# A change to a kernel

A Trainium2 kernel in raw Bass. Each change is traced through the code before it is run; then its result is given, and at the end why.

## The inputs

From the reference program:

~~~python
kernel_name = 'mk_seq_preln_d1_jaxref_r8_6383b8'
~~~

The reference program's inputs, by name, type and shape:

~~~text
L0_attn_x: float32 [8, 512, 128]
L0_attn_Wq: float32 [128, 128]
L0_attn_bq: float32 [128]
L0_attn_Wk: float32 [128, 128]
L0_attn_bk: float32 [128]
L0_attn_Wv: float32 [128, 128]
L0_attn_bv: float32 [128]
L0_attn_q_scale: float32 [8]
L0_attn_q_bias: float32 [8]
L0_attn_k_scale: float32 [8]
L0_attn_k_bias: float32 [8]
L0_attn_v_scale: float32 [8]
L0_attn_v_bias: float32 [8]
L0_attn_Wo: float32 [128, 128]
L0_attn_bo: float32 [128]
L0_ffn_w_gate: int32 [384, 128]
L0_ffn_w_up: int32 [384, 128]
L0_ffn_w_down: int32 [128, 384]
~~~

## The kernel

This version passes the check below. Parts that the changes do not touch are left out, as marked.

~~~python
import numpy as np
import concourse.bass as bass
from concourse import mybir
from contextlib import ExitStack
F32 = mybir.dt.float32
BF16 = mybir.dt.bfloat16
I32 = mybir.dt.int32
ALU = mybir.AluOpType
ACT = mybir.ActivationFunctionType
AX = mybir.AxisListType
B, S, D = 8, 512, 128
NH, HD = 16, 8
HID = 384
P = 128
NT = S // P
NF = HID // P
NG = 4
NU = NG * NT
PAIRS = NH // 2
STRIP = 32
HC = HD + 1
NO = 2
PART_ROWS = 6 * HD
SHIFT_ROWS = 2
ROWS = PART_ROWS + SHIFT_ROWS
HALF = 64
LN_EPS, HEAD_EPS = 1e-5, 1e-6
W_SCALE = float(np.float32(1.0 / 127.0))
SCORE_BOUND = 60.0
RSQRT_SEED = float(0x5F3759DF)
PLACES = [[(0, 0, 1, 3), (1, 0, 3, 2), (1, 5, 1, 1)], [(0, 3, 1, 2), (1, 1, 3, 2)], [(0, 5, 1, 1), (1, 2, 1, 1)]]
WARM_UP = 10
STACK_DMAS = 2 * 2
PART_DMAS = sum(len(p) for p in PLACES)
SIDE = {1: ["a_xT"], 2: ["b_OT1", "a_q"], 3: ["b_onT", "a_k"], 4: ["b_Wo", "a_v"], 5: ["a_var"],
        6: ["b_x2T"], 7: ["b_g0"], 8: ["a_rq", "a_rk"], 9: ["b_u0", "b_g1"], 10: ["b_u1", "c_OT0"],
        11: ["b_g2", "b_u2"], 13: ["b_d0"], 14: ["b_d1"]}
BANK = {"a_xT": 0, "b_OT1": 1, "a_q": 2, "b_onT": 0, "a_k": 1, "b_Wo": 2, "a_v": 0, "a_var": 1,
        "b_x2T": 2, "b_g0": 0, "a_rq": 1, "a_rk": 2, "b_u0": 1, "b_g1": 2, "b_u1": 0, "c_OT0": 1, "b_g2": 2,
        "b_u2": 0, "b_d0": 1}
SIDE_ORDER = [p for u in range(NU) for p in SIDE.get(u, []) if p != "b_d1"]
PHASE_PIECES = {
    "before": ["a_xT", "a_v", "a_q", "a_k", "a_var", "a_rq", "a_rk"],
    "first": [p for p in SIDE_ORDER if p[0] != "b"],
    "loop": SIDE_ORDER,
    "last": [p for p in SIDE_ORDER if p[0] != "a"],
    "after": [p for p in SIDE_ORDER if p[0] == "b"],
}
def sequence_of(piece, i):
    return {"a": i + 1, "b": i - 1, "c": i}[piece[0]]
def occupants_before(phase, i, piece):
    def same_bank(p):
        return BANK[p] == BANK[piece]
    own = [p for p in PHASE_PIECES[phase] if same_bank(p)]
    k = own.index(piece)
    if k:
        return [(own[k - 1], sequence_of(own[k - 1], i))]
    before = {"before": [], "first": ["before"], "loop": ["first", "loop"], "last": ["loop"], "after": ["last"]}
    lasts = {[p for p in PHASE_PIECES[ph] if same_bank(p)][-1] for ph in before[phase]}
    return [(p, sequence_of(p, i - 1)) for p in sorted(lasts)]
def at_least(eng, sem, value):
    if not (isinstance(value, int) and value <= 0):
        eng.wait_ge(sem, value)
def wait_apart(eng, sem, value, passed):
    at_least(eng, sem, value)
    eng.sem_inc(passed, 1)
def build(nc, x_d, Wq_d, bq_d, Wk_d, bk_d, Wv_d, bv_d, qs_d, qb_d, ks_d, kb_d, vs_d, vb_d, Wo_d, bo_d,
          wg_d, wu_d, wd_d, parts_d, maxes_d, out_d):
    ctx = ExitStack()
    with ctx:
        def sb(name, shape, dt=F32):
            return ctx.enter_context(nc.sbuf_tensor(name, shape, dt))
        def ps(name, shape, dt=F32):
            return ctx.enter_context(nc.psum_tensor(name, shape, dt))
        def sem(name):
            return ctx.enter_context(nc.semaphore(name))
# ... lines 77 to 91 left out
        wg_i = sb("wg_i", [P, NF, D], I32)
        wu_i = sb("wu_i", [P, NF, D], I32)
        wd_i = sb("wd_i", [P, NF, D], I32)
# ... lines 95 to 97 left out
        wgT = sb("wgT", [P, NF, P])
        wuT = sb("wuT", [P, NF, P])
        wdT = sb("wdT", [P, NF, P])
# ... lines 101 to 131 left out
        on = sb("on", [P, NT, D])
# ... lines 133 to 138 left out
        x2 = sb("x2", [P, NT, D])
# ... lines 140 to 144 left out
        x2T = sb("x2T", [P, S])
        th = sb("th", [P, NF, S])
        ga = sb("ga", [P, NF, S])
        hT = sb("hT", [P, NF, S])
        y = sb("y", [P, NT, D])
        scores = ps("scores", [P, 4, S])
        oacc = ps("oacc", [P, S])
        side = ps("side", [P, 3, S])
        w_loaded = sem("w_loaded")
        bias_loaded = sem("bias_loaded")
        prm_loaded = sem("prm_loaded")
        wi_loaded = sem("wi_loaded")
# ... lines 157 to 162 left out
        out_stored = sem("out_stored")
# ... lines 164 to 195 left out
        qksq_done = sem("qksq_done")
# ... lines 197 to 201 left out
        r_filled = sem("r_filled")
# ... lines 203 to 229 left out
        x2T_filled = sem("x2T_filled")
        x2T_done = sem("x2T_done")
        g_filled = sem("g_filled")
        u_filled = sem("u_filled")
        tanh_done = sem("tanh_done")
        ga_done = sem("ga_done")
        h_done = sem("h_done")
        d_filled = sem("d_filled")
        y_done = sem("y_done")
        read_out = {"xT": (xnT_done, 1, 0), "q": (qkc_done, 2, 0), "k": (qkc_done, 2, 1), "v": (vc_done, 1, 0),
                    "var": (hv_done, 2, 0), "rq": (qkn_done, 2, 0), "rk": (qkn_done, 2, 1),
                    "onT": (onT_done, 1, 0), "Wo": (x2_done, 1, 0), "x2T": (x2T_done, 1, 0), "d0": (y_done, 1, 0)}
        read_out.update({f"OT{o}": (on_done, NO, o) for o in range(NO)})
        read_out.update({f"g{j}": (ga_done, NF, j) for j in range(NF)})
        read_out.update({f"u{j}": (h_done, NF, j) for j in range(NF)})
        x_t = x_d.rearrange("b (p t) d -> b p t d", t=NT)
        out_t = out_d.rearrange("b (p t) d -> b p t d", t=NT)
        head_vec = [qs_d, qb_d, ks_d, kb_d, vs_d, vb_d]
        N_W, N_AUX = 3 + 1, 6 + 2
        block = ctx.enter_context(nc.Block())
        @block.sync
        def _(sp):
            def load_x(b):
                if not (isinstance(b, int) and b == 0):
                    wait_apart(sp, xn_done, NT * b, passed)
                sp.dma_start(x_in[:, :, :], x_t[b, :, :, :]).then_inc(x_loaded, 16)
            def store_parts(b):
                if not (isinstance(b, int) and b == 0):
                    wait_apart(sp, stackB_loaded, 16 * STACK_DMAS * b, passed)
                for part, places in enumerate(PLACES):
                    wait_apart(sp, part_done, 3 * b + part + 1, passed)
                    for which, slot, step, n in places:
                        src = parts[:, part:part + 1, which, :]
                        sp.dma_start(parts_d[which, :, slot:slot + step * (n - 1) + 1:step, :],
                                     src if n == 1 else src.broadcast_to((P, n, S))).then_inc(parts_stored, 16)
            def load_stack(b, half, loaded):
                wait_apart(sp, parts_stored, 16 * PART_DMAS * (b + 1), passed)
                if not (isinstance(b, int) and b == 0):
                    wait_apart(sp, qk_done, 2 * NU * b - (NU if half == 0 else 0), passed)
                for parity in range(2):
                    for which, stack in ((0, qst[:, :, parity, :]), (1, kst[:, :, :])):
                        r0 = HALF * parity
                        src = parts_d[which].rearrange("(c z d) r s -> z (d r) c s", z=2, d=HD)[parity]
                        sp.dma_start(stack[r0:r0 + PART_ROWS, 4 * half:4 * half + 4, :],
                                     src[:, 4 * half:4 * half + 4, :]).then_inc(loaded, 16)
            def load_res(b):
                wait_apart(sp, xbo_done, b, passed)
                sp.dma_start(x_res[:, :, :], x_t[b, :, :, :]).then_inc(xres_loaded, 16)
            def store_out(b):
                wait_apart(sp, y_done, b + 1, passed)
                sp.dma_start(out_t[b, :, :, :], y[:, :, :]).then_inc(out_stored, 16)
            def shift_rows(i):
                sp.wait_ge(mx_parts, 2 * (i + 1))
                for part, src in enumerate((mx_hi, mx_lo)):
                    sp.dma_start(maxes_d[part].rearrange("h t p -> (h t) p"), src[:, :])\
                      .then_inc(maxes_stored, 16)
                sp.wait_ge(maxes_stored, 32 * (i + 1))
                for parity in range(2):
                    r0 = HALF * parity + PART_ROWS
                    sp.dma_start(qst[r0:r0 + 2, :, parity, :],
                                 maxes_d.rearrange("r (c z) t p -> z r c (t p)", z=2)[parity])\
                      .then_inc(shift_loaded, 16)
            load_x(0)
            for k, src in enumerate(head_vec[:4]):
                sp.dma_start(prm[:, k, :], src.rearrange("(a n) -> a n", a=1)).then_inc(prm_loaded, 16)
            for k, src in enumerate(head_vec):
                sp.dma_start(affine[:, k:k + 1],
                             src.rearrange("(a d b) -> a d b", a=1, b=1).broadcast_to((NH, HD, 1)))\
                  .then_inc(aux_loaded, 16)
            for dst, src in ((wg_i, wg_d.rearrange("(j p) d -> p j d", p=P)),
                             (wu_i, wu_d.rearrange("(j p) d -> p j d", p=P)),
                             (wd_i, wd_d.rearrange("p (j h) -> p j h", j=NF))):
                sp.dma_start(dst[:, :, :], src).then_inc(wi_loaded, 16)
            sp.dma_start(wo_raw[:, :], Wo_d).then_inc(aux_loaded, 16)
            sp.dma_start(bo_row[:, :], bo_d.rearrange("(a n) -> a n", a=1).broadcast_to((P, D)))\
              .then_inc(aux_loaded, 16)
            load_x(1)
            load_res(0)
            sp.wait_ge(stacks_init, 2)
            store_parts(0)
            load_stack(0, 0, stackA_loaded)
            sp.wait_ge(flag_ready, 1)
            needs_max = sp.value_load(flag[0:1, 0:1], min_val=0, max_val=1)
            def turn(i, phase):
                load_stack(i, 1, stackB_loaded)
                with sp.If(needs_max > 0):
                    shift_rows(i)
                if not (isinstance(i, int) and i + 2 >= B):
                    load_x(i + 2)
                if phase in ("first", "loop"):
                    store_parts(i + 1)
                    load_stack(i + 1, 0, stackA_loaded)
                if phase in ("loop", "last"):
                    load_res(i)
                    store_out(i - 1)
# ... lines 325 to 330 left out
            store_out(B - 1)
            sp.wait_ge(out_stored, 16 * B)
            sp.wait_ge(parts_stored, 16 * PART_DMAS * B)
            with sp.If(needs_max > 0):
                sp.wait_ge(maxes_stored, 32 * B)
        @block.gpsimd
        def _(pool):
            pool.memset(ident[:, :], 0.0).then_inc(filled, 1)
            pool.memset(group8[:, :], 1.0 / HD).then_inc(filled, 1)
            pool.memset(neg_half[:, :], -0.5).then_inc(filled, 1)
            pool.wait_ge(filled, 3)
            pool.affine_select(out=ident[:, :], in_=ident[:, :], compare_op=ALU.not_equal, fill=1.0, base=0,
                               pattern=[[-1, P]], channel_multiplier=1).then_inc(filled, 1)
            blocks = group8[:, :].rearrange("p (h d) -> p h d", d=HD)
            pool.affine_select(out=blocks, in_=blocks, compare_op=ALU.is_ge, fill=0.0, base=0,
                               pattern=[[-HD, NH], [0, HD]], channel_multiplier=1).then_inc(filled, 1)
            pool.wait_ge(filled, 5)
            pool.affine_select(out=blocks, in_=blocks, compare_op=ALU.is_ge, fill=0.0, base=HD - 1,
                               pattern=[[HD, NH], [0, HD]], channel_multiplier=-1).then_inc(filled, 1)
            pool.wait_ge(filled, 6)
            pool.tensor_tensor(out=center[:, :], in0=ident[:, :], in1=group8[:, :], op=ALU.subtract)\
                .then_inc(consts, 1)
            def norm_power(b, mv, ve, rs, mv_done, ve_done, rs_done):
                wait_apart(pool, mv_done, NT * (b + 1), passed)
                pool.tensor_scalar(ve[:, :], mv[:, :, 1], LN_EPS, None, ALU.add).then_inc(ve_done, 1)
                pool.wait_ge(ve_done, b + 1)
                pool.tensor_tensor(out=rs[:, :], in0=ve[:, :], in1=neg_half[:, :], op=ALU.pow).then_inc(rs_done, 1)
            def v_squares(b):
                pool.wait_ge(vc_done, b + 1)
                pool.tensor_tensor(out=v_sq[:, :, :], in0=v_c[:, :, :], in1=v_c[:, :, :], op=ALU.mult)\
                    .then_inc(vsq_done, 1)
            def residual(b):
                pool.wait_ge(xres_loaded, 16 * (b + 1))
                at_least(pool, x2_done, b)
                pool.tensor_tensor(out=x_bo[:, :, :], in0=x_res[:, :, :],
                                   in1=bo2_row[:, :].unsqueeze(1).broadcast_to((P, NT, D)), op=ALU.add)\
                    .then_inc(xbo_done, 1)
            norm_power(0, mv1, ve1, rs1, mv1_done, ve1_done, rs1_done)
            pool.memset(vaug[:, :, :, :], 0.0).then_inc(filled, 1)
            pool.wait_ge(filled, 7)
            for k in range(2):
                ones = vaug[:, :, :, HC * k + HD].rearrange("p t (o k j) -> p k (t o) j", k=2, j=NG)[:, k, :, :]
                pool.memset(ones, 1.0).then_inc(consts, 1)
            pool.memset(qst[:, :, :, :].bitcast(I32), 0).then_inc(stacks_init, 1)
            pool.memset(kst[:, :, :], 1.0).then_inc(stacks_init, 1)
            v_squares(0)
            pool.wait_ge(bo2_done, 1)
            def turn(i, phase):
                if phase in ("first", "loop"):
                    norm_power(i + 1, mv1, ve1, rs1, mv1_done, ve1_done, rs1_done)
                if phase != "first":
                    residual(i - 1)
                if phase != "first":
                    norm_power(i - 1, mv2, ve2, rs2, mv2_done, ve2_done, rs2_done)
                if phase in ("first", "loop"):
                    v_squares(i + 1)
            turn(0, "first")
            turn(1, "loop")
            with pool.Fori(2, B - 1) as i:
                turn(i, "loop")
            turn(B - 1, "last")
            residual(B - 1)
            norm_power(B - 1, mv2, ve2, rs2, mv2_done, ve2_done, rs2_done)
        @block.scalar
        def _(act):
            for k, src in enumerate((Wq_d, Wk_d, Wv_d)):
                act.dma_start(wraw[:, k, :], src).then_inc(w_loaded, 16)
            act.dma_start(wraw[:, 3, :], bv_d.rearrange("(a n) -> a n", a=1).broadcast_to((P, D)))\
               .then_inc(w_loaded, 16)
            for k, src in enumerate((bq_d, bk_d)):
                act.dma_start(bias_col[:, k:k + 1], src.rearrange("(p a) -> p a", a=1)).then_inc(bias_loaded, 16)
            act.wait_ge(wi_loaded, 48)
            for dst, src, factor in ((wg_f, wg_i, W_SCALE), (wu_f, wu_i, W_SCALE), (wd_f, wd_i, W_SCALE / 2)):
                act.activation(dst[:, :, :], src[:, :, :], ACT.Copy, scale=factor).then_inc(ints_floated, 1)
            def tanh(b, j, bank):
                act.wait_ge(g_filled, NF * b + j + 1)
                act.activation(th[:, j, :], side[:, bank, :], ACT.Tanh, scale=0.5).then_inc(tanh_done, 1)
            def copy_o(b, o):
                act.wait_ge(pv_done, NU * b + NU // NO * (o + 1))
                at_least(act, OT_filled, NO * b + o)
                act.activation(osb[:, :], oacc[:, :], ACT.Copy).then_inc(osb_done, 1)
            def squares(b):
                for w in range(2):
                    act.wait_ge(qkc_done, 2 * b + w + 1)
                    act.activation(qk_sq[:, w, :], qk_c[:, w, :], ACT.Square).then_inc(qksq_done, 1)
            squares(0)
            for m, wT in enumerate((wgT, wuT, wdT)):
                act.wait_ge(wT_filled, m + 1)
                act.activation(wT[:, :, :], scores[:, m, 0:NF * P].rearrange("p (j d) -> p j d", j=NF), ACT.Copy)\
                   .then_inc(wT_copied, 1)
            SQUARES_AT = 4
            TANH_AT = {7: 0, 9: 1, 11: 2}
            def turn(i, phase):
                for u in range(NU):
                    kt = u % NT
                    at_least(act, pv_done, NU * i + u - NT + 1)
                    for c in range(2):
                        act.wait_ge(qk_done, 2 * NU * i + 2 * u + c + 1)
                        act.activation(probs[:, kt, 2 * c:2 * c + 2, :], scores[:, 2 * c:2 * c + 2, :], ACT.Exp)\
                           .then_inc(exp_done, 1)
                        if c == 0 and u == 1 and phase != "first":
                            copy_o(i - 1, 1)
                        if c == 0 and u == NU // NO + 1:
                            copy_o(i, 0)
                    if phase in ("first", "loop") and u == SQUARES_AT:
                        squares(i + 1)
                    if phase != "first" and u in TANH_AT:
                        j = TANH_AT[u]
                        tanh(i - 1, j, BANK[f"b_g{j}"])
            turn(0, "first")
            turn(1, "loop")
            with act.Fori(2, B - 1) as i:
                turn(i, "loop")
            turn(B - 1, "last")
            copy_o(B - 1, 1)
            for j in range(NF):
                tanh(B - 1, j, BANK[f"b_g{j}"])
        @block.tensor
        def _(pe):
            pe.wait_ge(filled, 4)
            for _ in range(WARM_UP):
                pe.matmul(scores[:, 3, 0:P], ident[:, :], ident[:, :], start=True, stop=True)
            pe.wait_ge(consts, 1)
            pe.wait_ge(bias_loaded, 32)
            for k in range(2):
                last = pe.matmul(scores[:, 0, k:k + 1], center[:, :], bias_col[:, k:k + 1], start=True, stop=True)
            last.then_inc(bias_filled, 1)
            def prepare_later_weights():
                pe.wait_ge(small_done, 3)
                pe.matmul(scores[:, 3, 0:D], vb_rep[:, :], wo_raw[:, :], start=True, stop=True).then_inc(bo2_filled, 1)
                pe.wait_ge(bias_centred, 1)
                for m, w in enumerate((wg_f, wu_f, wd_f)):
                    pe.wait_ge(ints_floated, m + 1)
                    for j in range(NF):
                        last = pe.transpose(scores[:, m, j * P:(j + 1) * P], w[:, j, :], ident[:, :])
                    last.then_inc(wT_filled, 1)
            def bank_free(phase, i, piece):
                for p, b in occupants_before(phase, i, piece):
                    done, per_sequence, place = read_out[p[2:]]
                    at_least(pe, done, per_sequence * b + place + 1)
                return side[:, BANK[piece], :]
            def transposes(dst, src):
                for t in range(NT):
                    last = pe.transpose(dst[:, t * P:(t + 1) * P], src(t), ident[:, :])
                return last
            def piece(name, phase, i):
                what = name[2:]
                b = sequence_of(name, i)
                if name != "b_d1":
                    bank = bank_free(phase, i, name)
                else:
                    bank = side[:, BANK["b_d0"], :]
                if what == "xT":
                    pe.wait_ge(xn_done, NT * (b + 1))
                    transposes(bank, lambda t: xn[:, t, :]).then_inc(xT_filled, 1)
                elif what in ("q", "k"):
                    pe.wait_ge(xnT_done, b + 1)
                    w = 0 if what == "q" else 1
                    pe.matmul(bank, wqkv[:, w, :], xnT[:, :], start=True, stop=True)\
                      .then_inc(q_filled if what == "q" else k_filled, 1)
                elif what == "v":
                    pe.wait_ge(xnT_done, b + 1)
                    for t in range(NT):
                        last = pe.matmul(bank[:, t * D:(t + 1) * D], xnT[:, t * P:(t + 1) * P], wqkv[:, 2, :],
                                         start=True, stop=True)
                    last.then_inc(v_filled, 1)
                elif what == "var":
                    pe.wait_ge(qksq_done, 2 * (b + 1))
                    for w in range(2):
                        for t in range(NT):
                            o = (w * NT + t) * NH
                            last = pe.matmul(bank[:, o:o + NH], qk_sq[:, w, t * P:(t + 1) * P],
                                             group8[:, 0:P:HD], start=True, stop=True)
                    last.then_inc(var_filled, 1)
                elif what in ("rq", "rk"):
                    pe.wait_ge(rsqrt_done, 2 * (b + 1))
                    w = 0 if what == "rq" else 1
                    transposes(bank, lambda t: hyx[:, w, t, :, :])\
                        .then_inc(r_filled, 1)
                elif what[:2] == "OT":
                    pe.wait_ge(osb_done, NO * b + int(what[2]) + 1)
                    transposes(bank, lambda t: osb[:, t * P:(t + 1) * P]).then_inc(OT_filled, 1)
                elif what == "onT":
                    pe.wait_ge(on_done, NO * (b + 1))
                    transposes(bank, lambda t: on[:, t, :]).then_inc(onT_filled, 1)
                elif what == "Wo":
                    pe.wait_ge(onT_done, b + 1)
                    for t in range(NT):
                        last = pe.matmul(bank[:, t * D:(t + 1) * D], onT[:, t * P:(t + 1) * P], wo[:, :],
                                         start=True, stop=True)
                    last.then_inc(Wo_filled, 1)
                elif what == "x2T":
                    pe.wait_ge(x2n_done, NT * (b + 1))
                    transposes(bank, lambda t: x2n[:, t, :]).then_inc(x2T_filled, 1)
                elif what[0] in "gu":
                    j = int(what[1])
                    pe.wait_ge(x2T_done, b + 1)
                    pe.matmul(bank, (wgT if what[0] == "g" else wuT)[:, j, :], x2T[:, :], start=True, stop=True)\
                      .then_inc(g_filled if what[0] == "g" else u_filled, 1)
                else:
                    pe.wait_ge(h_done, NF * (b + 1))
                    half = int(what[1])
                    for t in (2 * half, 2 * half + 1):
                        for j in range(NF):
                            last = pe.matmul(bank[:, t * D:(t + 1) * D], hT[:, j, t * P:(t + 1) * P], wdT[:, j, :],
                                             start=(j == 0), stop=(j == NF - 1))
                    if half == 1:
                        last.then_inc(d_filled, 1)
            def scores_of(i, u, c):
                g, kt = u // NT, u % NT
                at_least(pe, exp_done, 2 * NU * i + 2 * u + c - 1)
                pair = 2 * g + c
                for parity in range(2):
                    last = pe.matmul(scores[:, 2 * c + parity, :], kst[:, pair, kt * P:(kt + 1) * P],
                                     qst[:, pair, parity, :], start=True, stop=True)
                last.then_inc(qk_done, 1)
            def times_v(i, n):
                g, kt = (n % NU) // NT, n % NT
                at_least(pe, exp_done, 2 * NU * i + 2 * n + 2)
                if n % NU in (0, NU // 2):
                    pe.wait_ge(vaugA_done if n % NU == 0 else vaugB_done, i + 1)
                first, last_of_half = n % (NU // NO) == 0, n % (NU // NO) == NU // NO - 1
                if first:
                    at_least(pe, osb_done, NO * i + g // 2)
                for j in range(NG):
                    last = pe.matmul(oacc[STRIP * j:STRIP * (j + 1), :], vaug[:, kt, NG * g + j, :],
                                     probs[:, kt, j, :], start=first, stop=last_of_half)
                last.then_inc(pv_done, 1)
            def row_max_scores(i):
                for h in range(NH):
                    parity, pair = h % 2, h // 2
                    r = slice(HALF * parity, HALF * parity + PART_ROWS)
                    for t in range(NT):
                        n = NT * h + t
                        at_least(pe, mx_taken, NH * NT * i + n - 3 if n >= 4 else NH * NT * i)
                        pe.matmul(scores[:, n % 4, :], qst[r, pair, parity, t * P:(t + 1) * P], kst[r, pair, :],
                                  start=True, stop=True).then_inc(mx_filled, 1)
                wait_apart(pe, mx_taken, NH * NT * (i + 1), passed)
                pe.transpose(scores[0:NH * NT, 0, 0:P], mx[:, :, :], ident[:, :]).then_inc(mxT_filled, 1)
                pe.wait_ge(shift_loaded, 32 * (i + 1))
            for name in PHASE_PIECES["before"]:
                if name == "a_v":
                    pe.wait_ge(w_centred, 1)
                if name == "a_rq":
                    prepare_later_weights()
                piece(name, "before", -1)
            pe.wait_ge(wT_copied, 3)
            pe.wait_ge(bo2_done, 1)
            pe.wait_ge(flag_ready, 1)
            needs_max = pe.value_load(flag[0:1, 0:1], min_val=0, max_val=1)
            def turn(i, phase):
                pe.wait_ge(stackA_loaded, 16 * STACK_DMAS * (i + 1))
                with pe.If(needs_max > 0):
                    pe.wait_ge(stackB_loaded, 16 * STACK_DMAS * (i + 1))
                    at_least(pe, exp_done, 2 * NU * i)
                    row_max_scores(i)
                for u in range(NU):
                    if u == NU // 2:
                        pe.wait_ge(stackB_loaded, 16 * STACK_DMAS * (i + 1))
                    todo = [p for p in SIDE.get(u, []) if p == "b_d1" and phase != "first" or p in PHASE_PIECES[phase]]
                    scores_of(i, u, 0)
                    if u >= 2 or phase != "first":
                        times_v(i, u - 2)
                    scores_of(i, u, 1)
                    for name in todo:
                        piece(name, phase, i)
            turn(0, "first")
            turn(1, "loop")
            with pe.Fori(2, B - 1) as i:
                turn(i, "loop")
            turn(B - 1, "last")
            times_v(B, -2)
            times_v(B, -1)
            for name in PHASE_PIECES["after"]:
                piece(name, "after", B)
                if name == "b_d0":
                    piece("b_d1", "after", B)
        @block.vector
        def _(dve):
            def centre_weights():
                dve.wait_ge(w_loaded, 16 * N_W)
                heads = wraw[:, :, :].rearrange("p k (h d) -> p (k h) d", d=HD)
                dve.reduce_sum(head_sum[:, :], heads, AX.X).then_inc(head_sums_done, 1)
                dve.wait_ge(head_sums_done, 1)
                dve.scalar_tensor_tensor(out=wqkv[:, :, :].rearrange("p k (h d) -> p (k h) d", d=HD),
                                         in0=head_sum[:, :].unsqueeze(2).broadcast_to((P, 4 * NH, HD)),
                                         scalar=-1.0 / HD, in1=heads, op0=ALU.mult, op1=ALU.add).then_inc(w_centred, 1)
            def centre_biases():
                dve.wait_ge(bias_filled, 1)
                dve.tensor_copy(bias_cen[:, :], scores[:, 0, 0:2]).then_inc(bias_centred, 1)
            def prepare_small():
                dve.wait_ge(aux_loaded, 16 * N_AUX)
                dve.tensor_scalar(q_aff[:, :], affine[:, 0:2], HD ** -0.5, None, ALU.mult).then_inc(small_done, 1)
                dve.tensor_copy(vb_rep[:, :], affine[:, 5:6].broadcast_to((P, P))).then_inc(small_done, 1)
                dve.tensor_scalar(wo[:, :], wo_raw[:, :], affine[:, 4:5], None, ALU.mult).then_inc(small_done, 1)
            def output_bias():
                dve.wait_ge(bo2_filled, 1)
                dve.tensor_tensor(out=bo2_row[:, :], in0=scores[:, 3, 0:D], in1=bo_row[:, :], op=ALU.add)\
                   .then_inc(bo2_done, 1)
            def score_bound():
                steps = [0]
                def link(ins):
                    steps[0] += 1
                    ins.then_inc(bound_step, 1)
                    dve.wait_ge(bound_step, steps[0])
                dve.wait_ge(prm_loaded, 64)
                link(dve.tensor_tensor(out=prm2[:, :, :], in0=prm[:, :, :], in1=prm[:, :, :], op=ALU.mult))
                link(dve.reduce_max(bnd[:, 0:2], prm2[:, 0:4:2, :], AX.X))
                link(dve.reduce_sum(bnd[:, 2:4], prm2[:, 1:4:2, :], AX.X))
                link(dve.scalar_tensor_tensor(out=bnd[:, 4:6], in0=bnd[:, 0:2], scalar=float(HD), in1=bnd[:, 2:4],
                                              op0=ALU.mult, op1=ALU.add))
                link(dve.tensor_tensor(out=bnd[:, 6:7], in0=bnd[:, 4:5], in1=bnd[:, 5:6], op=ALU.mult))
                link(dve.tensor_scalar(bnd[:, 7:8], bnd[:, 6:7], SCORE_BOUND ** 2 * HD / 4, -1.0, ALU.is_le, ALU.mult))
                dve.tensor_scalar(flag[:, :], bnd[:, 7:8], 1.0, None, ALU.add).then_inc(flag_ready, 1)
            def norm_stats(b, src, stats, mv, src_ready, stats_done, mv_done):
                src_ready()
                for t in range(NT):
                    dve.bn_stats(stats[:, t, :], src[:, t, :]).then_inc(stats_done, 1)
                for t in range(NT):
                    wait_apart(dve, stats_done, NT * b + t + 1, passed)
                    dve.bn_aggr(mv[:, t, :], stats[:, t, :]).then_inc(mv_done, 1)
            def norm_apply(b, src, dst, mv, rs, rs_done, done):
                dve.wait_ge(rs_done, b + 1)
                for t in range(NT):
                    dve.tensor_scalar(dst[:, t, :], src[:, t, :], mv[:, t, 0:1], rs[:, t:t + 1],
                                      ALU.subtract, ALU.mult).then_inc(done, 1)
            def ln1_stats(b):
                norm_stats(b, x_in, stats1, mv1, lambda: dve.wait_ge(x_loaded, 16 * (b + 1)), stats1_done, mv1_done)
            def ln1_apply(b):
                norm_apply(b, x_in, xn, mv1, rs1, rs1_done, xn_done)
            def copy_xT(b):
                dve.wait_ge(xT_filled, b + 1)
                dve.tensor_copy(xnT[:, :], side[:, BANK["a_xT"], :])\
                   .then_inc(xnT_done, 1)
            def centred(b, w):
                name, sem_f = (("a_q", q_filled), ("a_k", k_filled))[w]
                dve.wait_ge(sem_f, b + 1)
                dve.tensor_scalar(qk_c[:, w, :], side[:, BANK[name], :], bias_cen[:, w:w + 1], None, ALU.add)\
                   .then_inc(qkc_done, 1)
            def centred_v(b):
                dve.wait_ge(v_filled, b + 1)
                at_least(dve, vaugB_done, b)
                dve.tensor_tensor(out=v_c[:, :, :],
                                  in0=side[:, BANK["a_v"], :].rearrange("p (t d) -> p t d", t=NT),
                                  in1=wqkv[:, 3, :].unsqueeze(1).broadcast_to((P, NT, D)), op=ALU.add)\
                   .then_inc(vc_done, 1)
            def variances(b):
                dve.wait_ge(vsq_done, b + 1)
                dve.reduce_sum(v_sum[:, :], v_sq[:, :, :].rearrange("p t (h d) -> p (t h) d", d=HD), AX.X)\
                   .then_inc(vsum_done, 1)
                dve.wait_ge(var_filled, b + 1)
                dve.tensor_scalar(hv[:, 0:2, :, :].rearrange("p w t h -> p (w t h)"),
                                  side[:, BANK["a_var"], 0:2 * NT * NH], HEAD_EPS, None, ALU.add)\
                   .then_inc(hv_done, 1)
                dve.wait_ge(vsum_done, b + 1)
                dve.tensor_scalar(hv[:, 2, :, :].rearrange("p t h -> p (t h)"), v_sum[:, :], 1.0 / HD, HEAD_EPS,
                                  ALU.mult, ALU.add).then_inc(hv_done, 1)
                dve.wait_ge(hv_done, 2 * (b + 1))
                dve.tensor_scalar(hy[:, :, :, :].bitcast(I32), hv[:, :, :, :].bitcast(I32), -0.5, RSQRT_SEED,
                                  ALU.mult, ALU.add).then_inc(seed_done, 1)
                dve.wait_ge(seed_done, b + 1)
                newton_step(b, 0)
            v_all, y_all, t_all = (z[:, :, :, :].rearrange("p w t h -> p (w t h)") for z in (hv, hy, ht))
            def newton_step(b, k):
                def step(ins, n):
                    ins.then_inc(newton, 1)
                    dve.wait_ge(newton, 8 * b + 3 * k + n)
                step(dve.tensor_tensor(out=t_all, in0=y_all, in1=y_all, op=ALU.mult), 1)
                step(dve.scalar_tensor_tensor(out=t_all, in0=t_all, scalar=-0.5, in1=v_all,
                                              op0=ALU.mult, op1=ALU.mult), 2)
                if k < 2:
                    step(dve.scalar_tensor_tensor(out=y_all, in0=t_all, scalar=1.5, in1=y_all,
                                                  op0=ALU.add, op1=ALU.mult), 3)
            def rsqrt_end(b):
                newton_step(b, 1)
                newton_step(b, 2)
                nqk = 2 * NT * NH
                dve.scalar_tensor_tensor(out=hyx[:, :, :, :, :].rearrange("p w t h d -> p (w t h) d"),
                                         in0=t_all[:, 0:nqk].unsqueeze(2).broadcast_to((P, nqk, HD)), scalar=1.5,
                                         in1=y_all[:, 0:nqk].unsqueeze(2).broadcast_to((P, nqk, HD)),
                                         op0=ALU.add, op1=ALU.mult).then_inc(rsqrt_done, 1)
                dve.scalar_tensor_tensor(out=y_all[:, nqk:], in0=t_all[:, nqk:], scalar=1.5, in1=y_all[:, nqk:],
                                         op0=ALU.add, op1=ALU.mult).then_inc(rsqrt_done, 1)
            def normed(b):
                dve.wait_ge(r_filled, 2 * (b + 1))
                for w, name in enumerate(("a_rq", "a_rk")):
                    dve.tensor_tensor(out=qk_n[:, w, :], in0=side[:, BANK[name], :], in1=qk_c[:, w, :], op=ALU.mult)\
                       .then_inc(qkn_done, 1)
                for w in range(2):
                    sc, bi = ((q_aff[:, 0:1], q_aff[:, 1:2]), (affine[:, 2:3], affine[:, 3:4]))[w]
                    dve.wait_ge(qkn_done, 2 * b + w + 1)
                    dve.tensor_scalar(qk_f[:, w, :], qk_n[:, w, :], sc, bi, ALU.mult, ALU.add).then_inc(qkf_done, 1)
                at_least(dve, parts_stored, 16 * PART_DMAS * b)
                dve.wait_ge(qkf_done, 2 * (b + 1))
                dve.tensor_copy(parts[:, 0, :, :], qk_f[:, :, :]).then_inc(part_done, 1)
                dve.wait_ge(part_done, 3 * b + 1)
                dve.tensor_tensor(out=qk_r[:, :, :], in0=qk_f[:, :, :], in1=parts[:, 0, :, :], op=ALU.subtract)\
                   .then_inc(rest_done, 1)
            def lower_parts(b):
                dve.wait_ge(rest_done, b + 1)
                dve.tensor_copy(parts[:, 1, :, :], qk_r[:, :, :]).then_inc(part_done, 1)
                dve.wait_ge(part_done, 3 * b + 2)
                dve.tensor_tensor(out=parts[:, 2, :, :], in0=qk_r[:, :, :], in1=parts[:, 1, :, :], op=ALU.subtract)\
                   .then_inc(part_done, 1)
            def fill_v(b, half):
                at_least(dve, pv_done, NU * b - (NU // 2 if half == 0 else 0))
                if half == 0:
                    dve.wait_ge(rsqrt_done, 2 * (b + 1))
                for k in range(2):
                    hs = slice(NG * (2 * half + k), NG * (2 * half + k + 1))
                    v = v_c[:, :, :].rearrange("p t (h d) -> p t h d", d=HD)[:, :, hs, :]
                    last = dve.tensor_tensor(out=vaug[:, :, hs, HC * k:HC * k + HD], in0=v,
                                             in1=hy[:, 2, :, hs].unsqueeze(3).broadcast_to((P, NT, NG, HD)),
                                             op=ALU.mult)
                last.then_inc(vaugA_done if half == 0 else vaugB_done, 1)
            def divide(b, half):
                o = side[:, BANK[("c_OT0", "b_OT1")[half]], :].rearrange("p (t j x) -> p t j x", t=NT, j=NG)
                dve.wait_ge(OT_filled, NO * b + half + 1)
                if half == 0:
# ... lines 750 to 755 left out
                for k in range(2):
                    h0 = NG * (2 * half + k)
                    last = dve.tensor_tensor(
                        out=on[:, :, h0 * HD:(h0 + NG) * HD].rearrange("p t (j d) -> p t j d", d=HD),
                        in0=o[:, :, :, HC * k:HC * k + HD],
                        in1=rinv[:, k, :, :].unsqueeze(3).broadcast_to((P, NT, NG, HD)), op=ALU.mult)
                last.then_inc(on_done, 1)
            def copy_onT(b):
                dve.wait_ge(onT_filled, b + 1)
                dve.tensor_copy(onT[:, :], side[:, BANK["b_onT"], :])\
                   .then_inc(onT_done, 1)
            def ln2_stats(b):
                dve.wait_ge(Wo_filled, b + 1)
                dve.wait_ge(xbo_done, b + 1)
                dve.tensor_tensor(out=x2[:, :, :], in0=side[:, BANK["b_Wo"], :].rearrange("p (t d) -> p t d", t=NT),
                                  in1=x_bo[:, :, :], op=ALU.add).then_inc(x2_done, 1)
                norm_stats(b, x2, stats2, mv2, lambda: dve.wait_ge(x2_done, b + 1), stats2_done, mv2_done)
            def ln2_apply(b):
                norm_apply(b, x2, x2n, mv2, rs2, rs2_done, x2n_done)
            def copy_x2T(b):
                dve.wait_ge(x2T_filled, b + 1)
                dve.tensor_copy(x2T[:, :], side[:, BANK["b_x2T"], :])\
                   .then_inc(x2T_done, 1)
            def silu_up(b, j):
                dve.wait_ge(tanh_done, NF * b + j + 1)
                dve.scalar_tensor_tensor(out=ga[:, j, :], in0=th[:, j, :], scalar=1.0, in1=side[:, BANK[f"b_g{j}"], :],
                                         op0=ALU.add, op1=ALU.mult)\
                   .then_inc(ga_done, 1)
                dve.wait_ge(u_filled, NF * b + j + 1)
                dve.wait_ge(ga_done, NF * b + j + 1)
                dve.tensor_tensor(out=hT[:, j, :], in0=side[:, BANK[f"b_u{j}"], :], in1=ga[:, j, :], op=ALU.mult)\
                   .then_inc(h_done, 1)
            def result(b):
                dve.wait_ge(d_filled, b + 1)
                at_least(dve, out_stored, 16 * b)
                dve.tensor_tensor(out=y[:, :, :], in0=side[:, BANK["b_d0"], :].rearrange("p (t d) -> p t d", t=NT),
                                  in1=x2[:, :, :], op=ALU.add).then_inc(y_done, 1)
            def row_maxima(i):
                for n in range(NH * NT):
                    dve.wait_ge(mx_filled, NH * NT * i + n + 1)
                    dve.tensor_reduce(out=mx[:, n // NT, n % NT:n % NT + 1], in_=scores[:, n % 4, :], axis=AX.X,
                                      op=ALU.max, negate=True).then_inc(mx_taken, 1)
                dve.wait_ge(mxT_filled, i + 1)
                at_least(dve, maxes_stored, 32 * i)
                dve.tensor_copy(mx_hi[:, :], scores[0:NH * NT, 0, 0:P]).then_inc(mx_parts, 1)
                dve.wait_ge(mx_parts, 2 * i + 1)
                dve.tensor_tensor(out=mx_lo[:, :], in0=scores[0:NH * NT, 0, 0:P], in1=mx_hi[:, :], op=ALU.subtract)\
                   .then_inc(mx_parts, 1)
            ln1_stats(0)
            centre_weights()
            ln1_apply(0)
            copy_xT(0)
            centre_biases()
            score_bound()
            centred_v(0)
            prepare_small()
            dve.wait_ge(bias_centred, 1)
            centred(0, 0)
            centred(0, 1)
            variances(0)
            output_bias()
            rsqrt_end(0)
            dve.wait_ge(small_done, 3)
            normed(0)
            lower_parts(0)
            dve.wait_ge(consts, 3)
            fill_v(0, 0)
            dve.wait_ge(flag_ready, 1)
            needs_max = dve.value_load(flag[0:1, 0:1], min_val=0, max_val=1)
            def turn(i, phase):
                ahead = phase in ("first", "loop")
                behind = phase != "first"
                with dve.If(needs_max > 0):
                    row_maxima(i)
                if ahead:
                    ln1_stats(i + 1)
                    ln1_apply(i + 1)
                    copy_xT(i + 1)
                fill_v(i, 1)
                if behind:
                    divide(i - 1, 1)
                if ahead:
                    centred(i + 1, 0)
                if behind:
                    copy_onT(i - 1)
                if ahead:
                    centred(i + 1, 1)
                if behind:
                    ln2_stats(i - 1)
                if ahead:
                    centred_v(i + 1)
                if behind:
                    ln2_apply(i - 1)
                if ahead:
                    variances(i + 1)
                if behind:
                    copy_x2T(i - 1)
                if ahead:
                    rsqrt_end(i + 1)
                    normed(i + 1)
                if behind:
                    silu_up(i - 1, 0)
                if ahead:
                    lower_parts(i + 1)
                if behind:
                    silu_up(i - 1, 1)
                divide(i, 0)
                if ahead:
                    fill_v(i + 1, 0)
                if behind:
                    silu_up(i - 1, 2)
                    result(i - 1)
            turn(0, "first")
            turn(1, "loop")
            with dve.Fori(2, B - 1) as i:
                turn(i, "loop")
            turn(B - 1, "last")
            divide(B - 1, 1)
            copy_onT(B - 1)
            ln2_stats(B - 1)
            ln2_apply(B - 1)
            copy_x2T(B - 1)
            for j in range(NF):
                silu_up(B - 1, j)
            result(B - 1)
INPUTS = ["L0_attn_x", "L0_attn_Wq", "L0_attn_bq", "L0_attn_Wk", "L0_attn_bk", "L0_attn_Wv", "L0_attn_bv",
          "L0_attn_q_scale", "L0_attn_q_bias", "L0_attn_k_scale", "L0_attn_k_bias", "L0_attn_v_scale",
          "L0_attn_v_bias", "L0_attn_Wo", "L0_attn_bo", "L0_ffn_w_gate", "L0_ffn_w_up", "L0_ffn_w_down"]
def kernel(**inputs):
    from concourse import bacc
    from concourse.bass_utils import run_bass_kernel_spmd
    nc = bacc.Bacc("TRN2", target_bir_lowering=False, num_devices=1)
    arrays, args = {}, []
    for name in INPUTS:
        a = np.ascontiguousarray(inputs[name])
        arrays["in_" + name] = a
        args.append(nc.dram_tensor("in_" + name, a.shape, mybir.dt.from_np(a.dtype), kind="ExternalInput").ap())
    parts = nc.dram_tensor("parts_dram", (2, P, 6, S), BF16, kind="Internal").ap()
    maxes = nc.dram_tensor("maxes_dram", (2, NH, NT, P), BF16, kind="Internal").ap()
    out = nc.dram_tensor("out_dram", (B, S, D), F32, kind="ExternalOutput").ap()
# ... lines 896 to 899 left out
~~~

## The check

Each version is built for the chip and then run in the instruction-level simulator with its race detector on. The run must end, and the outputs must be finite and agree with the reference within bounds. A version can fail by a data race, a semaphore race, a deadlock, NaN or inf, wrong values, a read of memory that it has not written, or a refusal by the build. The simulator fills memory that was never written with NaN and refuses most reads of bytes that still belong to an earlier tile.

## Change 1, to the kernel above

~~~diff
--- before.py
+++ after.py
@@ -44,7 +44,7 @@
     "first": [p for p in SIDE_ORDER if p[0] != "b"],
     "loop": SIDE_ORDER,
     "last": [p for p in SIDE_ORDER if p[0] != "a"],
-    "after": [p for p in SIDE_ORDER if p[0] == "b"],
+    "after": ["b_OT1", "b_onT", "b_Wo", "b_x2T"],
 }
 def sequence_of(piece, i):
     return {"a": i + 1, "b": i - 1, "c": i}[piece[0]]
@@ -246,6 +246,9 @@
         out_t = out_d.rearrange("b (p t) d -> b p t d", t=NT)
         head_vec = [qs_d, qb_d, ks_d, kb_d, vs_d, vb_d]
         N_W, N_AUX = 3 + 1, 6 + 2
+        last_gates = [scores[:, j, :] for j in range(NF)]
+        last_ups = [scores[:, 3, :], side[:, BANK["b_onT"], :], side[:, BANK["b_OT1"], :]]
+        last_downs = [oacc[:, 0:D], side[:, BANK["b_x2T"], 0:D], scores[:, 0, 0:D], scores[:, 1, 0:D]]
         block = ctx.enter_context(nc.Block())
         @block.sync
         def _(sp):
@@ -290,16 +293,17 @@
                                  maxes_d.rearrange("r (c z) t p -> z r c (t p)", z=2)[parity])\
                       .then_inc(shift_loaded, 16)
             load_x(0)
+            sp.wait_ge(w_loaded, 16 * N_W)
+            for dst, src in ((wg_i, wg_d.rearrange("(j p) d -> p j d", p=P)),
+                             (wu_i, wu_d.rearrange("(j p) d -> p j d", p=P)),
+                             (wd_i, wd_d.rearrange("p (j h) -> p j h", j=NF))):
+                sp.dma_start(dst[:, :, :], src).then_inc(wi_loaded, 16)
             for k, src in enumerate(head_vec[:4]):
                 sp.dma_start(prm[:, k, :], src.rearrange("(a n) -> a n", a=1)).then_inc(prm_loaded, 16)
             for k, src in enumerate(head_vec):
                 sp.dma_start(affine[:, k:k + 1],
                              src.rearrange("(a d b) -> a d b", a=1, b=1).broadcast_to((NH, HD, 1)))\
                   .then_inc(aux_loaded, 16)
-            for dst, src in ((wg_i, wg_d.rearrange("(j p) d -> p j d", p=P)),
-                             (wu_i, wu_d.rearrange("(j p) d -> p j d", p=P)),
-                             (wd_i, wd_d.rearrange("p (j h) -> p j h", j=NF))):
-                sp.dma_start(dst[:, :, :], src).then_inc(wi_loaded, 16)
             sp.dma_start(wo_raw[:, :], Wo_d).then_inc(aux_loaded, 16)
             sp.dma_start(bo_row[:, :], bo_d.rearrange("(a n) -> a n", a=1).broadcast_to((P, D)))\
               .then_inc(aux_loaded, 16)
@@ -402,9 +406,9 @@
             act.wait_ge(wi_loaded, 48)
             for dst, src, factor in ((wg_f, wg_i, W_SCALE), (wu_f, wu_i, W_SCALE), (wd_f, wd_i, W_SCALE / 2)):
                 act.activation(dst[:, :, :], src[:, :, :], ACT.Copy, scale=factor).then_inc(ints_floated, 1)
-            def tanh(b, j, bank):
+            def tanh(b, j, gate):
                 act.wait_ge(g_filled, NF * b + j + 1)
-                act.activation(th[:, j, :], side[:, bank, :], ACT.Tanh, scale=0.5).then_inc(tanh_done, 1)
+                act.activation(th[:, j, :], gate, ACT.Tanh, scale=0.5).then_inc(tanh_done, 1)
             def copy_o(b, o):
                 act.wait_ge(pv_done, NU * b + NU // NO * (o + 1))
                 at_least(act, OT_filled, NO * b + o)
@@ -436,7 +440,7 @@
                         squares(i + 1)
                     if phase != "first" and u in TANH_AT:
                         j = TANH_AT[u]
-                        tanh(i - 1, j, BANK[f"b_g{j}"])
+                        tanh(i - 1, j, side[:, BANK[f"b_g{j}"], :])
             turn(0, "first")
             turn(1, "loop")
             with act.Fori(2, B - 1) as i:
@@ -444,7 +448,7 @@
             turn(B - 1, "last")
             copy_o(B - 1, 1)
             for j in range(NF):
-                tanh(B - 1, j, BANK[f"b_g{j}"])
+                tanh(B - 1, j, last_gates[j])
         @block.tensor
         def _(pe):
             pe.wait_ge(filled, 4)
@@ -495,8 +499,8 @@
                                          start=True, stop=True)
                     last.then_inc(v_filled, 1)
                 elif what == "var":
-                    pe.wait_ge(qksq_done, 2 * (b + 1))
                     for w in range(2):
+                        pe.wait_ge(qksq_done, 2 * b + w + 1)
                         for t in range(NT):
                             o = (w * NT + t) * NH
                             last = pe.matmul(bank[:, o:o + NH], qk_sq[:, w, t * P:(t + 1) * P],
@@ -603,8 +607,17 @@
             times_v(B, -1)
             for name in PHASE_PIECES["after"]:
                 piece(name, "after", B)
-                if name == "b_d0":
-                    piece("b_d1", "after", B)
+            pe.wait_ge(x2T_done, B)
+            for banks, w, done in ((last_gates, wgT, g_filled), (last_ups, wuT, u_filled)):
+                for j in range(NF):
+                    pe.matmul(banks[j], w[:, j, :], x2T[:, :], start=True, stop=True).then_inc(done, 1)
+            for j in range(NF):
+                pe.wait_ge(h_done, NF * (B - 1) + j + 1)
+                for t in range(NT):
+                    down = pe.matmul(last_downs[t], hT[:, j, t * P:(t + 1) * P], wdT[:, j, :],
+                                     start=(j == 0), stop=(j == NF - 1))
+                    if j == NF - 1:
+                        down.then_inc(d_filled, 1)
         @block.vector
         def _(dve):
             def centre_weights():
@@ -712,8 +725,8 @@
                 dve.scalar_tensor_tensor(out=y_all[:, nqk:], in0=t_all[:, nqk:], scalar=1.5, in1=y_all[:, nqk:],
                                          op0=ALU.add, op1=ALU.mult).then_inc(rsqrt_done, 1)
             def normed(b):
-                dve.wait_ge(r_filled, 2 * (b + 1))
                 for w, name in enumerate(("a_rq", "a_rk")):
+                    dve.wait_ge(r_filled, 2 * b + w + 1)
                     dve.tensor_tensor(out=qk_n[:, w, :], in0=side[:, BANK[name], :], in1=qk_c[:, w, :], op=ALU.mult)\
                        .then_inc(qkn_done, 1)
                 for w in range(2):
@@ -776,15 +789,19 @@
                 dve.wait_ge(x2T_filled, b + 1)
                 dve.tensor_copy(x2T[:, :], side[:, BANK["b_x2T"], :])\
                    .then_inc(x2T_done, 1)
-            def silu_up(b, j):
+            def silu(b, j, gate):
                 dve.wait_ge(tanh_done, NF * b + j + 1)
-                dve.scalar_tensor_tensor(out=ga[:, j, :], in0=th[:, j, :], scalar=1.0, in1=side[:, BANK[f"b_g{j}"], :],
+                dve.scalar_tensor_tensor(out=ga[:, j, :], in0=th[:, j, :], scalar=1.0, in1=gate,
                                          op0=ALU.add, op1=ALU.mult)\
                    .then_inc(ga_done, 1)
+            def times_up(b, j, up):
                 dve.wait_ge(u_filled, NF * b + j + 1)
                 dve.wait_ge(ga_done, NF * b + j + 1)
-                dve.tensor_tensor(out=hT[:, j, :], in0=side[:, BANK[f"b_u{j}"], :], in1=ga[:, j, :], op=ALU.mult)\
+                dve.tensor_tensor(out=hT[:, j, :], in0=up, in1=ga[:, j, :], op=ALU.mult)\
                    .then_inc(h_done, 1)
+            def silu_up(b, j):
+                silu(b, j, side[:, BANK[f"b_g{j}"], :])
+                times_up(b, j, side[:, BANK[f"b_u{j}"], :])
             def result(b):
                 dve.wait_ge(d_filled, b + 1)
                 at_least(dve, out_stored, 16 * b)
@@ -802,19 +819,19 @@
                 dve.tensor_tensor(out=mx_lo[:, :], in0=scores[0:NH * NT, 0, 0:P], in1=mx_hi[:, :], op=ALU.subtract)\
                    .then_inc(mx_parts, 1)
             ln1_stats(0)
+            ln1_apply(0)
             centre_weights()
-            ln1_apply(0)
             copy_xT(0)
             centre_biases()
-            score_bound()
             centred_v(0)
-            prepare_small()
             dve.wait_ge(bias_centred, 1)
             centred(0, 0)
             centred(0, 1)
             variances(0)
+            prepare_small()
+            rsqrt_end(0)
+            score_bound()
             output_bias()
-            rsqrt_end(0)
             dve.wait_ge(small_done, 3)
             normed(0)
             lower_parts(0)
@@ -876,8 +893,14 @@
             ln2_apply(B - 1)
             copy_x2T(B - 1)
             for j in range(NF):
-                silu_up(B - 1, j)
-            result(B - 1)
+                silu(B - 1, j, last_gates[j])
+            for j in range(NF):
+                times_up(B - 1, j, last_ups[j])
+            dve.wait_ge(out_stored, 16 * (B - 1))
+            for t in range(NT):
+                dve.wait_ge(d_filled, B + t)
+                last = dve.tensor_tensor(out=y[:, t, :], in0=last_downs[t], in1=x2[:, t, :], op=ALU.add)
+            last.then_inc(y_done, 1)
 INPUTS = ["L0_attn_x", "L0_attn_Wq", "L0_attn_bq", "L0_attn_Wk", "L0_attn_bk", "L0_attn_Wv", "L0_attn_bv",
           "L0_attn_q_scale", "L0_attn_q_bias", "L0_attn_k_scale", "L0_attn_k_bias", "L0_attn_v_scale",
           "L0_attn_v_bias", "L0_attn_Wo", "L0_attn_bo", "L0_ffn_w_gate", "L0_ffn_w_up", "L0_ffn_w_down"]
~~~

### Trace

**Step 1. The hunks in order.**
- `PHASE_PIECES["after"]` shrinks to b_OT1, b_onT, b_Wo, b_x2T.
- New names: `last_gates` = scores banks 0, 1, 2. `last_ups` = scores 3, side 0, side 1. `last_downs` = oacc, side 2, scores 0, scores 1 (first 128 columns).
- SP: waits `w_loaded` 64, then issues the three integer weight loads ahead of the parameter loads.
- ACT: `tanh` takes an access pattern; the final calls use `last_gates`.
- PE `var`: waits `qksq_done` per w.
- PE tail: three gates, three ups, then downs with j outermost; `d_filled` rises four times.
- DVE `normed`: waits `r_filled` per w.
- DVE: `silu_up` is split into `silu` and `times_up`.
- DVE prologue: reordered around ln1_apply, centre_weights, score_bound, prepare_small, rsqrt_end.
- DVE tail: all silus, all times_up, then four additions into y.

**Step 2. SP wait against ACT.** `w_loaded` gets 3 + 1 DMAs of 16, so 64, exactly 16 * N_W. ACT issues these before its first wait, `wi_loaded` 48. SP then supplies 3 * 16 = 48. Could each wait on the other? No: the four ACT DMAs depend on nothing. Totals on `prm_loaded` (64) and `aux_loaded` (128) are unchanged.

**Step 3. DVE prologue order.** `ln1_apply(0)` needs `rs1_done` 1 from the pool, whose `norm_power(0)` needs only `mv1_done` 4 and its own constants. `centre_weights` is no part of that chain, so moving it later holds nothing back. PE waits `w_centred` before a_v, the first user of wqkv; a_xT comes before and does not read it.

**Step 4. prepare_small after variances(0): a cycle?** PE order is xT, v, q, k, var, `prepare_later_weights`, rq, rk. `variances(0)` needs `vsq_done` (pool, after `vc_done` 1) and `var_filled` (PE, after ACT squares). PE reaches var before its wait on `small_done` 3. ACT reaches `squares(0)` after the integer casts, which need only `wi_loaded`. DVE then raises `small_done` to 3. `rsqrt_end(0)` waits only on its own newton counts, 4 to 8, continuing the 3 from variances, and gives `rsqrt_done` 2. `output_bias` needs `bo2_filled`, which PE gives after `small_done` 3. `normed(0)` needs r_filled 1: PE has passed ints_floated and `rsqrt_done` 2 by then. No cycle.

**Step 5. Values read after the moves.** `q_aff` and `affine` are read in `normed(0)` behind `wait_ge(small_done, 3)`. `bias_cen` is behind `wait_ge(bias_centred, 1)`. `flag` is written later, but SP, PE and DVE each wait `flag_ready` 1 before value_load. SP's wait sits after `store_parts(0)` and `load_stack`, which need `part_done` 3, raised by DVE after score_bound.
PE writes `scores[:, 0]` for the weight transposes behind `bias_centred` 1, so the bias read is closed too.

**Step 6. var per w.** For b = 0: waits 1, then 2. ACT raises `qksq_done` once for w = 0, then once for w = 1, so value 2b+1 means slice 0 is complete. Bank 1's earlier occupant a_k is waited by `bank_free`: `qkc_done` 2b+2, before either w. `var_filled` still rises only on the final matmul.

**Step 7. normed per w.** rq is in bank 1, rk in bank 2. With `r_filled` 2b+1 DVE reads bank 1 while PE may write bank 2: separate banks. In the loop turns bank 1's next writer b_u0 waits `qkn_done` 2b+1. The WAR on hyx stays closed, since the wait for 2b+2 still precedes the next rsqrt_end.

**Step 8. "after" bank waits.** b_OT1 (bank 1): last occupant of "last" is b_d0 with sequence 6, so `y_done` >= 7. b_onT (bank 0): b_u2, `h_done` >= 21. b_Wo (bank 2): b_g2, `ga_done` >= 21. b_x2T (bank 2): after b_Wo, `x2_done` >= 8. All are reachable from turn 7 and the DVE tail.

**Step 9. Gates and ups over scores and side.** Could an Exp still be reading scores? `times_v(8, -1)` waits `exp_done` 2*16*8 - 2 + 2 = 256, every Exp. Side 0 held onT: Wo waited `onT_done` 8. Side 1 held OT1: onT waited `on_done` 16. `divide` is partly left out, but its printed end increments `on_done` on the last multiply that reads o. x2T is filled: `wait_ge(x2T_done, B)`, 8. Writing th again: ACT waits `g_filled` 22, 23, 24, given after x2T_done 8, which follows DVE's sequence-6 silus.

**Step 10. Down banks.** The first downs run at `h_done` 22.
- oacc: its last reader is `copy_o(7, 1)`; piece b_OT1 waited `osb_done` 16.
- side 2: copy_x2T, closed by x2T_done 8.
- scores 0: tanh 0 and silu 0 both precede times_up 0, through `tanh_done` 22 and `ga_done` 22.
- scores 1: is gate 1 still being read? times_up(7, 0) waits only `ga_done` 22, not 23. But DVE issues silu 0, 1, 2 and then times_up 0. The Trainium skill's PSUM page calls the VectorE queue strict FIFO, and its VectorE page says the next op does not start until the pipe empties. So `h_done` 22 comes after silu 1's read. Silu 1 itself waited tanh_done 23, so ACT's read of bank 1 is over too.

The FIFO fact warns against same-engine read-after-write; that is not the relation here, and ga itself is guarded by `ga_done`.

**Step 11. Accumulation and bank conflicts.** Four groups are open at once. The skill's PSUM page says a first matmul clears written-bits over its whole bank. Do two groups share one? oacc, side 2, scores 0, scores 1 are four different banks (each 512 fp32), so none clears another. Ups are read from scores 3, side 0, side 1 while PE writes downs: disjoint. Gate 2 in scores 2 is not overwritten. For j = 0, start; j = 1 waits 23; j = 2 waits 24 and stops.

**Step 12. d_filled and y.** The turns leave `d_filled` at 7 (sequences 0 to 6). The tail makes it 8, 9, 10, 11 for t = 0..3, all from PE in order. DVE waits B + t = 8, 9, 10, 11: exact. When DVE reads oacc, PE writes side 2 or later banks. y is free by `out_stored` 112. `y_done` goes 7 to 8 on the fourth addition, and `store_out(7)` waits 8. Columns match: `last_downs[t]` uses hT rows t*P and x2[:, t, :].

**Step 13. Tail progress and operands.** Gates and ups wait on nothing past `x2T_done`; tanh then silu then times_up then downs follow one way. `h_done` before the tail is 21, so 22, 23, 24 fit. Each DVE operation has one PSUM input; matmul outputs are at most one bank. `tanh`'s other call passes the same side slice as before.

**Step 14. Weighing.** No fault found. The riskiest new access is the down matmul into scores 1 with only `h_done` 22 awaited; the three silus issued before the first `times_up`, each behind its `tanh_done` wait, close it. The forecast is a pass.

Verdict before the run: it passes the check (chance of passing: 92 in 100).

### Result

The version passed the check.

## Why change 1 passed

A near version failed with a semaphore race:

~~~text
SemaphoreRace: SP (I-54) waits for semaphore $100 w_loaded >= 16, which can be met by Activation (I-476) (incremented it to 16) and also by Activation (I-479) (incremented it to 64): on hardware the wait may pass after either.
~~~

From that version to this one (the hunks that bear on the fault; 8 others are left out):

~~~diff
--- before.py
+++ after.py
@@ -291,5 +294,5 @@
                       .then_inc(shift_loaded, 16)
             load_x(0)
-            sp.wait_ge(w_loaded, 16)
+            sp.wait_ge(w_loaded, 16 * N_W)
             for dst, src in ((wg_i, wg_d.rearrange("(j p) d -> p j d", p=P)),
                              (wu_i, wu_d.rearrange("(j p) d -> p j d", p=P)),
~~~

The place that the near version shows to be fragile is the wait added on SP before the three integer weight loads. `w_loaded` is raised by four ACT DMAs, three for `wraw[:, k, :]` and one for `wraw[:, 3, :]`, each by 16 and with no wait between them.

The near version had `sp.wait_ge(w_loaded, 16)`. The message says that wait can be met by Activation (I-476), which took the count to 16, and also by Activation (I-479), which took it to 64. The rule behind the message is that a wait races with an increment that it did not count when that increment can help meet the wait in place of a counted one and is ordered neither after the wait nor after the increments that the wait counted; no wait orders the later of the four DMAs in either way. The DMA page gives the hardware ground: a DMA's engines finish independently, and DMAs in flight that share a semaphore can fill each other's count.

Here `sp.wait_ge(w_loaded, 16 * N_W)` asks for 64. The code makes N_W = 3 + 1, and no other printed line raises `w_loaded`, so the wait needs every increment.

The new tail avoids this pattern. `d_filled` goes 8, 9, 10, 11, from four matmuls of one engine; the tensor page says matmuls start and complete in program order. The open down groups lie in four separate banks: oacc, side 2, scores 0 and scores 1.

The trace in hindsight. The forecast was right. Step 2 decided the place the near version shows: it counts four DMAs of 16 and finds 64 "exactly 16 * N_W". It asks only about deadlock and never says that a smaller value would be ambiguous. Step 10 is false in "the next op does not start until the pipe empties": the same page adds that a next op that is not held starts earlier, and every operand of `times_up` 0 starts at partition 0 as the silus' do. The order rests on the strict FIFO queue, since `times_up` 0 waits only `ga_done` 22. The pass settles that access for the simulator; the chip is not run. Step 9 used the partly unseen `divide`, though only through its printed end.

To carry over. When a wait is added on a semaphore that several DMAs raise with no wait between them, count all of them and check that the wait asks for the full total, not one DMA's share.
